# A change to a kernel

A Trainium2 kernel in Tile. Each change is traced through the code before it is run; then its result is given, and at the end why.

## The inputs

From the reference program:

~~~python
kernel_name = 'mk_adaln_ffn_d1_seqx_r4_f74301'
_drawn_inputs = setup_inputs
def setup_inputs(seed: int=0):
    np.random.seed(seed)
    _w = jnp.asarray
    def _rec_inputs():
        import jax
        import jax.numpy as jnp
        _rk = jax.random.key(seed)
        x = -1.394e-06 + 0.9999 * jax.random.normal(jax.random.fold_in(_rk, 1), (16, 256, 512), jnp.float32)
        _lenS = 256 - jax.random.randint(jax.random.fold_in(_rk, 7), (16,), 0, max(1, 256 // 4) + 1, jnp.int32)
        _lenS2 = 256 - jax.random.randint(jax.random.fold_in(_rk, 8), (16,), 0, max(1, 256 // 4) + 1, jnp.int32)
        cond_2048 = -0.00499425 + 1.0058 * jax.random.normal(jax.random.fold_in(_rk, 11), (16, 512), jnp.float32)
        return (x, cond_2048)
    x, cond_2048 = _rec_inputs()
    def _L0_cond_setup():
        import jax, jax.numpy as jnp
        import numpy as np
        B, T, D = (16, 128, 512)
        key = jax.random.key(seed)
        k0, k1, k2, k3 = jax.random.split(key, 4)
        scale = 1.0 / np.sqrt(D)
        return {'initial_state': jax.random.normal(k0, (B, D), jnp.float32), 'inputs': jax.random.normal(k1, (B, T, D), jnp.float32), 'W_ih': jax.random.normal(k2, (D, 3 * D), jnp.float32) * scale, 'W_hh': jax.random.normal(k3, (D, 3 * D), jnp.float32) * scale, 'b_ih': jnp.zeros((3 * D,), jnp.float32), 'b_hh': jnp.zeros((3 * D,), jnp.float32)}
    _L0_cond_all = _L0_cond_setup()
    _L0_cond_in = {k: v for k, v in _L0_cond_all.items() if k in ('W_ih', 'W_hh', 'b_ih', 'b_hh')}
    del _L0_cond_all
    def _L0_ffn_setup():
        import jax, jax.numpy as jnp
        import numpy as np
        IN_F, OUT_F = (512, 512)
        N_EXPERTS, RANK, TOP_K = (8, 128, 2)
        key = jax.random.key(seed)
        k_x, k_r, k_a, k_b = jax.random.split(key, 4)
        hidden_states = jax.random.normal(k_x, (4, 1024, IN_F), dtype=jnp.float32)
        router_w = jax.random.normal(k_r, (IN_F, N_EXPERTS), dtype=jnp.float32) * IN_F ** (-0.5)
        Wa = jax.random.normal(k_a, (N_EXPERTS, IN_F, RANK), dtype=jnp.float32) * IN_F ** (-0.5)
        Wb = jax.random.normal(k_b, (N_EXPERTS, RANK, OUT_F), dtype=jnp.float32) * RANK ** (-0.5)
        return {'hidden_states': hidden_states, 'router_w': router_w, 'Wa': Wa, 'Wb': Wb}
    _L0_ffn_all = _L0_ffn_setup()
    _L0_ffn_in = {k: v for k, v in _L0_ffn_all.items() if k in ('router_w', 'Wa', 'Wb')}
    del _L0_ffn_all
    return {'x': x, 'cond_2048': cond_2048, 'L0_cond_W_ih': _L0_cond_in['W_ih'], 'L0_cond_W_hh': _L0_cond_in['W_hh'], 'L0_cond_b_ih': _L0_cond_in['b_ih'], 'L0_cond_b_hh': _L0_cond_in['b_hh'], 'L0_ffn_router_w': _L0_ffn_in['router_w'], 'L0_ffn_Wa': _L0_ffn_in['Wa'], 'L0_ffn_Wb': _L0_ffn_in['Wb']}
def setup_inputs(seed=0):
    import zlib
    import numpy as np
    out = dict(_drawn_inputs(seed))
    spreads = {'L0_cond_b_ih': (0.0, 0.1), 'L0_cond_b_hh': (0.0, 0.1)}
    factors = {}
    for name, (base, spread) in spreads.items():
        noise = np.random.default_rng([zlib.crc32(name.encode()), seed]).standard_normal(out[name].shape)
        drawn = base * np.exp(spread * noise) if base else spread * noise
        out[name] = jnp.asarray(drawn.astype(out[name].dtype))
    for name, factor in factors.items():
        out[name] = (out[name] * factor).astype(out[name].dtype)
    return out
~~~

## The kernel

This version passes the check below. Parts that the changes do not touch are left out, as marked.

~~~python
from contextlib import ExitStack
import concourse.bass as bass
import concourse.tile as tile
from concourse import mybir
from concourse.masks import make_identity, make_upper_triangular
from concourse._compat import with_exitstack
FP = mybir.dt.float32
I32 = mybir.dt.int32
ORDER = mybir.DependencyInfo(
    mybir.DependencyClass.NoSync, mybir.DependencyReason.DATA
)
SYNC = mybir.DependencyInfo(
    mybir.DependencyClass.Sync, mybir.DependencyReason.DATA
)
AF = mybir.ActivationFunctionType
ALU = mybir.AluOpType
AX = mybir.AxisListType
PSUM = bass.MemoryType.PSUM
P = 128
TS = 8
CHUNKS = [6, 10, 8, 6]
LAG = 12
def keep_order(tc):
    last = {}
    for ins in list(tc.nc.cur_bb.bb.instructions):
        if ins.engine in last:
            tc.add_manual_dep(ins, last[ins.engine], ORDER, reason="order")
        last[ins.engine] = ins.name
@with_exitstack
def gru_moe_kernel(
# ... lines 31 to 38 left out
    router_w: bass.AP,
    wa: bass.AP,
    wb: bass.AP,
    out: bass.AP,
):
    nc = tc.nc
    pe, dve, act, pool, sp = nc.tensor, nc.vector, nc.scalar, nc.gpsimd, nc.sync
    B, T, D = x.shape
    E, _, R = wa.shape
    NJ = D // P
    NQ = P // 32
    NB = T // TS
    NM = TS // 2
    G = 3 * D
    HE = E // 2
    const = ctx.enter_context(tc.tile_pool(name="const", bufs=1))
    xp = ctx.enter_context(tc.tile_pool(name="xp", bufs=2))
    xtp = ctx.enter_context(tc.tile_pool(name="xtp", bufs=3))
    stp = ctx.enter_context(tc.tile_pool(name="stp", bufs=3))
    rwp = ctx.enter_context(tc.tile_pool(name="rwp", bufs=2))
    chk = ctx.enter_context(tc.tile_pool(name="chk", bufs=2))
    slb = ctx.enter_context(tc.tile_pool(name="slb", bufs=4))
    dram = ctx.enter_context(
        tc.tile_pool(name="dram", bufs=2, space=bass.MemoryType.DRAM)
    )
    dramc = ctx.enter_context(
        tc.tile_pool(name="dramc", bufs=1, space=bass.MemoryType.DRAM)
    )
    moe = ctx.enter_context(tc.tile_pool(name="moe", bufs=2))
    ps_g = ctx.enter_context(tc.tile_pool(name="ps_g", bufs=1, space=PSUM))
    ps_b = ctx.enter_context(tc.tile_pool(name="ps_b", bufs=3, space=PSUM))
    ps_r = ctx.enter_context(tc.tile_pool(name="ps_r", bufs=1, space=PSUM))
    def big(name):
        return ps_b.tile([P, 512], FP, tag="big", name=name)
    xs = {}
    def load_x(i):
        xt = xp.tile([P, NM, P], FP, tag="x", name=f"x_{i}")
        for j in range(NJ):
            for s in range(2):
                p0 = 32 * j + 16 * s
                sp.dma_start(
                    xt[p0 : p0 + B],
                    x[:, i * TS + s : (i + 1) * TS : 2, j * P : (j + 1) * P],
                )
        xs[i] = xt
    load_x(0)
    h0 = const.tile([P, P], FP, name="h0")
# ... lines 86 to 90 left out
    bias = const.tile([P, 4, P], FP, name="bias")
    bhh = const.tile([P, 2, P], FP, name="bhh")
# ... lines 93 to 101 left out
    wih = const.tile([P, NQ, G], FP, name="wih")
# ... lines 103 to 107 left out
    whh = const.tile([P, NQ, G], FP, name="whh")
# ... lines 109 to 114 left out
    wr_sb = const.tile([P, NQ, E], FP, name="wr_sb")
    wa_sb = const.tile([P, NQ, E, R], FP, name="wa_sb")
# ... lines 117 to 127 left out
    wb_sb = const.tile([P, E, D], FP, name="wb_sb")
    sp.dma_start(wb_sb, wb.rearrange("e r f -> r e f"))
    zero = const.tile([P, 512], FP, name="zero")
    pool.memset(zero, 0.0)
    ones = const.tile([P, 1], FP, name="ones")
    pool.memset(ones, 1.0)
    half = const.tile([P, 1], FP, name="half")
    pool.memset(half, 0.5)
    ident = const.tile([P, P], FP, name="ident")
    make_identity(nc, ident)
    upper = const.tile([P, P], FP, name="upper")
    make_upper_triangular(nc, upper, val=1.0, diag=False)
    ones_sq = const.tile([P, P], FP, name="ones_sq")
    pool.memset(ones_sq, 1.0)
    KM = max(CHUNKS)
    SM = max((2 * P * k + (P - 1) * E) // P for k in CHUNKS)
    pages = const.tile([P, KM], FP, name="pages")
    for k in range(KM):
        pool.memset(pages[:, k : k + 1], float(P * k))
    count = const.tile([P, SM], FP, name="count")
    for k in range(SM):
        pool.memset(count[:, k : k + 1], float(k))
    before = const.tile([P, E, E], FP, name="before")
# ... lines 151 to 153 left out
    x_slots = [
        dramc.tile([SM * P, D], FP, name=f"x_slots_{n}") for n in range(2)
# ... lines 156 to 160 left out
    def clear(n, k):
        ins = sp.dma_start(x_slots[n][k * P : (k + 1) * P, :], zero).ins
        x_users[n].append(ins.name)
    hists = []
    for n in range(3):
        hist = const.tile([P, TS, NQ, 48], FP, name=f"hist_{n}")
# ... lines 167 to 169 left out
    for n in range(2):
        pair = []
        for what in ("rn", "z"):
            g = ps_g.tile([P, 512], FP, name=f"{what}_{n}")
# ... lines 174 to 182 left out
    def seed(m):
        if m < T // 2:
            for n, b in enumerate((bias[:, 0:3, :], bias[:, 3:4, :])):
                b = b.rearrange("p g d -> p (g d)")
                ins = act.copy(banks[m % 2][n][:, 0 : b.shape[1]], b).ins
                if seeds:
                    tc.add_manual_dep(ins, seeds[-1].name, SYNC, reason="seen")
                seeds.append(ins)
    def trans_x(m):
        if m < T // 2:
            xt = xtp.tile([P, NQ, 32], FP, tag="xT", name=f"xT_{m}")
            dve.transpose(
                xt.rearrange("p q c -> p (q c)"), xs[m // NM][:, m % NM, :]
            )
            xts[m] = xt
    def gate_in(m, q, seen=None):
        w = wih[:, q, :].rearrange("p (g j d) -> p g j d", g=3, j=NJ)
        rn, zb = banks[m % 2]
        for j in range(NJ):
            pe.matmul(
                rn[32 * j : 32 * j + 32, 0 : 3 * P].rearrange(
                    "p (g d) -> p g d", g=3
                )[:, 0:3:2, :],
                lhsT=xts[m][:, q, :], rhs=w[:, 0:3:2, j, :],
                start=False, stop=(q == NQ - 1), skip_group_check=True,
            )
        for j in range(NJ):
            ins = pe.matmul(
                zb[32 * j : 32 * j + 32, 0:P],
                lhsT=xts[m][:, q, :], rhs=w[:, 1, j, :],
                start=False, stop=(q == NQ - 1), skip_group_check=True,
            ).ins
            if seen is not None and j == 0:
                tc.add_manual_dep(ins, seen.name, SYNC, reason="seen")
    def softmax(i, lg, nrm):
        rn = moe.tile([P, 1], FP, tag="rn", name=f"rn_{i}")
        dve.tensor_scalar_max(rn, nrm, 2e-12)
        dve.reciprocal(rn, rn)
        ls = moe.tile([P, E], FP, tag="ls", name=f"ls_{i}")
        dve.tensor_scalar_mul(ls, lg[:, 0:E], rn)
        mx = moe.tile([P, 1], FP, tag="mx", name=f"mx_{i}")
        dve.reduce_max(mx, ls, axis=AX.X)
        dve.tensor_scalar_mul(mx, mx, -1.0)
        ex = moe.tile([P, E], FP, tag="ex", name=f"ex_{i}")
        sm = moe.tile([P, 1], FP, tag="sm", name=f"sm_{i}")
        act.activation(ex, ls, AF.Exp, bias=mx, accum_out=sm)
        return ex, sm
    def top2(i, ex, sm, mask, cb):
        pr = moe.tile([P, 14], FP, tag="pr", name=f"pr_{i}")
        pool.memset(pr[:, E:14], 2.0)
        rs = moe.tile([P, 1], FP, tag="rs", name=f"rs_{i}")
        dve.reciprocal(rs, sm)
        dve.tensor_scalar_mul(pr[:, 0:E], ex, rs)
        m8 = moe.tile([P, 8], FP, tag="m8", name=f"m8_{i}")
        dve.max(m8, pr)
        rp = moe.tile([P, 14], FP, tag="rp", name=f"rp_{i}")
        dve.match_replace(rp, m8, pr, -1.0)
        s2 = moe.tile([P, 1], FP, tag="s2", name=f"s2_{i}")
        dve.tensor_scalar(s2, m8[:, 6:7], m8[:, 7:8], 2.0, ALU.add, ALU.mult)
        dve.reciprocal(s2, s2)
        dve.tensor_scalar(mask, rp[:, 0:E], 0.0, None, ALU.is_lt)
        dve.scalar_tensor_tensor(cb, pr[:, 0:E], s2, mask, ALU.mult, ALU.mult)
    class Chunk:
        def __init__(self, c, k):
            self.c, self.k = c, k
            self.n_slabs = (2 * P * k + (P - 1) * E) // P
            self.mask = chk.tile([P, KM + 1, E], FP, tag="mask", name=f"mask_{c}")
            self.pre = chk.tile([P, KM + 1, E], FP, tag="pre", name=f"pre_{c}")
            self.cb = chk.tile([P, KM, E], FP, tag="cb", name=f"cb_{c}")
            pool.memset(self.pre[:, 0, :], 0.0)
            pool.memset(self.mask[:, k, :], 0.0)
            self.x = x_slots[c % 2]
            self.y = dramc.tile([self.n_slabs * P, D], FP, name=f"y_slots_{c}")
            self.rows = []
            self.scatters, self.loads = [], []
        def ranks(self):
            c, k = self.c, self.k
            ps = ps_r.tile([P, 512], FP, tag="rt", name=f"rank_{c}")
            n = k * E
            pe.matmul(
                ps[:, 0 : n + E], lhsT=ones_sq,
                rhs=self.pre[:, 0 : k + 1, :].rearrange("p k e -> p (k e)"),
                start=True, stop=False,
            )
            pe.matmul(
                ps[:, 0 : n + E], lhsT=upper,
                rhs=self.mask[:, 0 : k + 1, :].rearrange("p k e -> p (k e)"),
                start=False, stop=True,
            )
            self.rank = chk.tile([P, KM + 1, E], FP, tag="rank", name=f"rk_{c}")
# ... lines 273 to 276 left out
        def places(self):
            c, k, S = self.c, self.k, self.n_slabs
            full = chk.tile([P, E, KM], FP, tag="full", name=f"full_{c}")
            dve.tensor_tensor(
                full[:, :, 0:k],
                self.rank[:, k, :, None].broadcast_to([P, E, k]),
                pages[:, None, 0:k].broadcast_to([P, E, k]),
                ALU.is_gt,
            )
            t8 = chk.tile([P, E], FP, tag="t8", name=f"t8_{c}")
            dve.reduce_sum(t8, full[:, :, 0:k], axis=AX.X)
            self.t8 = t8
        def places2(self):
            c, k, t8 = self.c, self.k, self.t8
            tri = chk.tile([P, E, E], FP, tag="tri", name=f"tri_{c}")
# ... lines 292 to 294 left out
            first = chk.tile([P, E], FP, tag="first", name=f"first_{c}")
            dve.reduce_sum(first, tri, axis=AX.X)
            slot = chk.tile([P, KM, E], FP, tag="slot", name=f"slot_{c}")
# ... lines 298 to 306 left out
        def places3(self):
            c, k, sv = self.c, self.k, self.sv
            self.hi = chk.tile([P, KM], FP, tag="hi", name=f"hi_{c}")
            dve.reduce_max(self.hi[:, 0:k], sv, axis=AX.X)
            lo = chk.tile([P, KM], FP, tag="lo", name=f"lo_{c}")
# ... lines 312 to 314 left out
            for v, what in ((self.hi, "ihi"), (lo, "ilo")):
                ix = chk.tile([P, KM], I32, tag=what, bufs=3, name=f"{what}_{c}")
# ... lines 317 to 320 left out
        def experts(self):
            c, k, S = self.c, self.k, self.n_slabs
            end = chk.tile([P, E], FP, tag="end", name=f"end_{c}")
            dve.tensor_add(end, self.first, self.t8)
            past = chk.tile([P, SM, E - 1], FP, tag="past", name=f"past_{c}")
# ... lines 326 to 331 left out
            ef = chk.tile([P, SM], FP, tag="ef", name=f"ef_{c}")
            dve.reduce_sum(ef[:, 0:S], past[:, 0:S, :], axis=AX.X)
            self.expert = chk.tile([P, SM], I32, tag="expert", name=f"expert_{c}")
            dve.tensor_copy(self.expert[:, 0:S], ef[:, 0:S])
        def weights(self):
            c, k = self.c, self.k
            eq = chk.tile([P, KM, E], FP, tag="eq", name=f"eq_{c}")
# ... lines 339 to 343 left out
            whi = chk.tile([P, KM], FP, tag="whi", bufs=3, name=f"whi_{c}")
            dve.reduce_sum(whi[:, 0:k], eq[:, 0:k, :], axis=AX.X)
            wlo = chk.tile([P, KM], FP, tag="wlo", bufs=3, name=f"wlo_{c}")
# ... lines 347 to 349 left out
        def fetch(self, k):
            ht = moe.tile([P, D], FP, tag="ht2", bufs=3, name=f"ht2_{self.c}_{k}")
            sp.dma_start(ht, self.rows[k].rearrange("b t d -> (b t) d"))
            self.ht = getattr(self, "ht", {})
            self.ht[k] = ht
        def scatter(self, k):
            for ix in self.idx:
                ins = pool.indirect_dma_start(
                    out=self.x[:, :],
                    out_offset=bass.IndirectOffsetOnAxis(ap=ix[:, k : k + 1], axis=0),
                    in_=self.ht[k][:, :],
                    in_offset=None,
                    bounds_check=SM * P - 1,
                    oob_is_err=False,
                ).ins
                key = f"scatter_{self.c}"
                if self.scatters:
                    tc.declare_no_dep(ins, group=key, reason="different slots")
                tc.add_to_no_dep_group(key, ins)
                for name in x_users[self.c % 2]:
                    tc.add_manual_dep(ins, name, SYNC, reason="slots")
                self.scatters.append(ins.name)
        def tables(self):
            k = self.k
            PE = [[] for _ in range(6)] + [[("ranks",)]]
            AFTER = [[] for _ in range(5)]
            AFTER.append([("fetch", m) for m in range(3)])
            AFTER += [
                [("places",), ("places2",)],
                [("places3",)],
                [("experts",)],
                [("weights",)],
            ]
            for m in range(k):
                if 8 + m == len(AFTER):
                    AFTER.append([])
                AFTER[8 + m].append(("scatter", m))
                if m + 3 < k:
                    AFTER[8 + m].append(("fetch", m + 3))
            PE += [[] for _ in range(len(AFTER) - len(PE))]
            self.PE, self.AFTER = PE, AFTER
    class Route:
        def __init__(self, i, hist, rows, chunk, k):
            self.i, self.hist, self.rows = i, hist, rows
            self.chunk, self.k = chunk, k
        def keep(self):
            hd = dram.tile([B, TS, D], FP, tag="H", bufs=14, name=f"H_{self.i}")
            for j in range(NJ):
                for s in range(2):
                    p0 = 32 * j + 16 * s
                    sp.dma_start(
                        hd[:, s:TS:2, j * P : (j + 1) * P],
                        self.rows[p0 : p0 + B, s:TS:2, :],
                    )
            self.chunk.rows.append(hd)
        def fetch(self):
            self.ht = moe.tile([P, D], FP, tag="ht", name=f"ht_{self.i}")
            sp.dma_start(
                self.ht, self.chunk.rows[self.k].rearrange("b t d -> (b t) d")
            )
        def logits(self):
            rt = ps_r.tile([P, 512], FP, tag="rt", name=f"rt_{self.i}")
            for q in range(NQ):
                pe.matmul(
                    rt[:, 0:E],
                    lhsT=self.hc[:, q, :], rhs=wr_sb[:, q, :],
                    start=(q == 0), stop=(q == NQ - 1),
                )
            self.rt = rt
        def gather(self):
            self.hc = moe.tile([P, NQ, P], FP, tag="hc", name=f"hc_{self.i}")
            for q in range(NQ):
                pool.tensor_copy(
                    self.hc[:, q, :].rearrange("p (b t) -> p b t", t=TS),
                    self.hist[:, :, q, 16:32].rearrange("p t b -> p b t"),
                )
        def soft0(self):
            self.lg = moe.tile([P, E], FP, tag="lgs", name=f"lg_{self.i}")
            dve.tensor_copy(self.lg, self.rt[:, 0:E])
        def norm(self):
            i = self.i
            ss = moe.tile([P, 1], FP, tag="ss", name=f"ss_{i}")
            act.activation(self.ht, self.ht, AF.Square, accum_out=ss)
            self.nrm = moe.tile([P, 1], FP, tag="nrm", name=f"nrm_{i}")
            pool.tensor_tensor(self.nrm, ss, half, ALU.pow)
        def soft1(self):
            self.ex, self.sm = softmax(self.i, self.lg, self.nrm)
        def soft2(self):
            ch, k = self.chunk, self.k
            top2(self.i, self.ex, self.sm, ch.mask[:, k, :], ch.cb[:, k, :])
            pool.tensor_add(ch.pre[:, k + 1, :], ch.pre[:, k, :], ch.mask[:, k, :])
        PE = [[], [("logits",)], [], [], [], []]
        AFTER = [
            [("keep",), ("gather",)],
            [("fetch",), ("soft0",)],
            [],
            [("norm",)],
            [("soft1",)],
            [("soft2",)],
        ]
    class Slab:
        def __init__(self, chunk, n):
            self.chunk, self.n = chunk, n
            self.name = f"{chunk.c}_{n}"
        def load(self):
            n, ch = self.n, self.chunk
            self.xg = slb.tile([P, P // 32, P], FP, tag="xg", name=f"xg_{self.name}")
            for j in range(NJ):
                ins = sp.dma_start(
                    self.xg[32 * j : 32 * j + 32],
                    ch.x[n * P : (n + 1) * P, j * P : (j + 1) * P].rearrange(
                        "(g s) d -> s g d", s=32
                    ),
                ).ins
                for name in ch.scatters:
                    tc.add_manual_dep(ins, name, SYNC, reason="slots")
                ch.loads.append(ins.name)
            if n == ch.n_slabs - 1:
                x_users[ch.c % 2] = ch.loads
        def weights(self):
            n = self.n
            e = pool.value_load(
                self.chunk.expert[0:1, n : n + 1], min_val=0, max_val=E - 1
            )
            self.wa = slb.tile([P, NQ, R], FP, tag="wag", name=f"wag_{self.name}")
            self.wb = slb.tile([P, D], FP, tag="wbg", name=f"wbg_{self.name}")
            pool.tensor_copy(
                self.wa,
                wa_sb[:, :, bass.ds(e, 1), :].rearrange("p q e r -> p (q e) r"),
            )
            pool.tensor_copy(
                self.wb, wb_sb[:, bass.ds(e, 1), :].rearrange("p e f -> p (e f)")
            )
        def turn(self):
            self.xt = slb.tile([P, NQ, P], FP, tag="xgT", bufs=2, name=f"xgT_{self.name}")
            dve.transpose(
                self.xt.rearrange("p q (g s) -> p g q s", s=32),
                self.xg.rearrange("p g (q c) -> p g q c", c=32),
            )
        def down(self):
            ps = big(f"at_ps_{self.name}")
            for q in range(NQ):
                for c in range(NJ):
                    c32 = slice(32 * c, 32 * c + 32)
                    pe.matmul(
                        ps[c32, 0:P], lhsT=self.wa[:, q, c32], rhs=self.xt[:, q, :],
                        start=(q == 0), stop=(q == NQ - 1),
                    )
            self.ps = ps
        def mid(self):
            self.at = slb.tile([P, P], FP, tag="at", bufs=2, name=f"at_{self.name}")
            act.copy(self.at, self.ps[:, 0:P])
        def up(self):
            ps = big(f"y_ps_{self.name}")
            for c in range(NJ):
                c32 = slice(32 * c, 32 * c + 32)
                pe.matmul(
                    ps[c32, :], lhsT=self.at[:, c32], rhs=self.wb,
                    start=True, stop=True,
                )
            self.ps = ps
        def store(self):
            n = self.n
            y = slb.tile([P, D], FP, tag="y", bufs=2, name=f"y_{self.name}")
            act.copy(y, self.ps)
            sp.dma_start(self.chunk.y[n * P : (n + 1) * P, :], y)
        PE = [[], [], [], [], [], [("down",)], [("up",)]]
        AFTER = [[("load",)], [], [("weights",)], [], [("turn",)], [("mid",)], [("store",)]]
    class Combine:
        def __init__(self, i, chunk, k):
            self.i, self.chunk, self.k = i, chunk, k
        def load(self):
            i, ch = self.i, self.chunk
            self.xr = moe.tile([P, D], FP, tag="xr", name=f"xr_{i}")
            sp.dma_start(self.xr, x[:, i * TS : (i + 1) * TS, :])
            self.y = []
            for n, ix in enumerate(ch.idx):
                y = slb.tile([P, D], FP, tag=f"yg{n}", bufs=2, name=f"yg_{i}_{n}")
                pool.indirect_dma_start(
                    out=y[:, :],
                    out_offset=None,
                    in_=ch.y[:, :],
                    in_offset=bass.IndirectOffsetOnAxis(
                        ap=ix[:, self.k : self.k + 1], axis=0
                    ),
                    bounds_check=ch.n_slabs * P - 1,
                    oob_is_err=False,
                )
                self.y.append(y)
        def add(self, n):
            i, k, o = self.i, self.k, self.xr
            dve.scalar_tensor_tensor(
                o, self.y[n], self.chunk.w[n][:, k : k + 1], o, ALU.mult, ALU.add
            )
            if n:
                sp.dma_start(out[:, i * TS : (i + 1) * TS, :], o)
        PE = [[], [], [], [], []]
        AFTER = [[("load",)], [], [], [("add", 0)], [("add", 1)]]
    class Moe:
        def __init__(self, i, hist):
            self.i, self.hist = i, hist
            self.ps = {}
        def prep(self):
            i = self.i
            hc = moe.tile([P, NQ, P], FP, tag="hc", name=f"hc_{i}")
            for q in range(NQ):
                pool.tensor_copy(
                    hc[:, q, :].rearrange("p (b t) -> p b t", t=TS),
                    self.hist[:, :, q, 16:32].rearrange("p t b -> p b t"),
                )
            sq = moe.tile([P, NQ, P], FP, tag="a", bufs=1, name=f"sq_{i}")
            pool.tensor_mul(sq, hc, hc)
            self.hc, self.sq = hc, sq
            self.xr = moe.tile([P, D], FP, tag="xr", name=f"xr_{i}")
            sp.dma_start(self.xr, x[:, i * TS : (i + 1) * TS, :])
        def route(self):
            i = self.i
            rt = ps_r.tile([P, 512], FP, tag="rt", name=f"rt_{i}")
            for q in range(NQ):
                pe.matmul(
                    rt[:, 0:E], lhsT=self.hc[:, q, :], rhs=wr_sb[:, q, :],
                    start=(q == 0), stop=(q == NQ - 1),
                )
            for q in range(NQ):
                pe.matmul(
                    rt[:, E : E + 1], lhsT=self.sq[:, q, :], rhs=ones,
                    start=(q == 0), stop=(q == NQ - 1),
                )
            self.rt = rt
        def soft1(self):
            i = self.i
            lg = moe.tile([P, E + 1], FP, tag="lg", name=f"lg_{i}")
            dve.tensor_copy(lg, self.rt[:, 0 : E + 1])
            nrm = moe.tile([P, 1], FP, tag="nrm", name=f"nrm_{i}")
            pool.tensor_tensor(nrm, lg[:, E : E + 1], half, ALU.pow)
            self.lg, self.nrm = lg, nrm
        def soft2(self):
            self.ex, self.sm = softmax(self.i, self.lg, self.nrm)
        def soft3(self):
            i = self.i
            mask = moe.tile([P, E], FP, tag="mask", name=f"mask_b{i}")
            self.cb = moe.tile([P, E], FP, tag="cb", name=f"cb_b{i}")
            top2(i, self.ex, self.sm, mask, self.cb)
            self.a = moe.tile([P, E, R], FP, tag="a", bufs=1, name=f"a_{i}")
            self.aT = moe.tile([P, E, P], FP, tag="aT", bufs=1, name=f"aT_{i}")
        def down(self, s, q):
            if q == 0:
                self.ps["a", s] = big(f"a_ps_{self.i}_{s}")
            for c in range(NJ):
                c32 = slice(32 * c, 32 * c + 32)
                pe.matmul(
                    self.ps["a", s][c32, :],
                    lhsT=self.hc[:, q, c32],
                    rhs=wa_sb[:, q, s * HE : (s + 1) * HE, :].rearrange(
                        "p e r -> p (e r)"
                    ),
                    start=(q == 0),
                    stop=(q == NQ - 1),
                )
        def scale(self, s):
            e4 = slice(s * HE, (s + 1) * HE)
            dve.tensor_mul(
                self.a[:, e4, :],
                self.ps.pop(("a", s)).rearrange("p (e r) -> p e r", e=HE),
                self.cb[:, e4, None].broadcast_to([P, HE, R]),
            )
        def trans(self, s):
            ps = big(f"aT_ps_{self.i}_{s}")
            for k in range(HE):
                pe.transpose(
                    ps[:, k * P : (k + 1) * P], self.a[:, s * HE + k, :], ident
                )
            self.ps["t", s] = ps
        def evict(self, s):
            act.copy(
                self.aT[:, s * HE : (s + 1) * HE, :].rearrange("p e t -> p (e t)"),
                self.ps.pop(("t", s)),
            )
        def up(self, e):
            if e == 0:
                self.ps["o"] = big(f"o_ps_{self.i}")
            for c in range(NJ):
                c32 = slice(32 * c, 32 * c + 32)
                pe.matmul(
                    self.ps["o"][c32, :],
                    lhsT=self.aT[:, e, c32],
                    rhs=wb_sb[:, e, :],
                    start=(e == 0),
                    stop=(e == E - 1),
                )
        def store(self):
            i = self.i
            dve.tensor_add(self.xr, self.ps.pop("o"), self.xr)
            sp.dma_start(out[:, i * TS : (i + 1) * TS, :], self.xr)
        PE = [
            [],
            [("route",)],
            [("down", 0, 0), ("down", 0, 1)],
            [("down", 0, 2), ("down", 0, 3)],
            [("down", 1, 0), ("down", 1, 1)],
            [("down", 1, 2), ("down", 1, 3), ("trans", 0)],
            [("trans", 1), ("up", 0), ("up", 1)],
            [("up", 2), ("up", 3)],
            [("up", 4), ("up", 5)],
            [("up", 6), ("up", 7)],
        ]
        AFTER = [
            [("prep",)],
            [("soft1",)],
            [("soft2",)],
            [("soft3",)],
            [("scale", 0)],
            [("evict", 0), ("scale", 1)],
            [("evict", 1)],
            [],
            [],
            [("store",)],
        ]
    def h_in(hist, t):
        return hist[:, t, :, 0:32] if t % 2 == 0 else hist[:, t, :, 16:48]
    def step(i, t, hT, hrow, rows):
        rn, zb = banks[(i * NM + t // 2) % 2]
        def new(what, bufs=3):
            return stp.tile([P, P], FP, tag=what, bufs=bufs, name=f"{what}_{i}_{t}")
        def w(q, j):
            return whh[:, q, :].rearrange("p (g j d) -> p g j d", g=3, j=NJ)[:, :, j, :]
        for q in range(NQ):
            for j in range(NJ):
                pe.matmul(
                    rn[32 * j : 32 * j + 32, 0 : 2 * P].rearrange(
                        "p (g d) -> p g d", g=2
                    ),
                    lhsT=hT[:, q, :], rhs=w(q, j)[:, 0:3:2, :],
                    start=False, stop=(q == NQ - 1), skip_group_check=True,
                )
        r = new("r", 4)
        act.activation(r, rn[:, 0:P], AF.Tanh, scale=0.5)
        for q in range(NQ):
            for j in range(NJ):
                pe.matmul(
                    zb[32 * j : 32 * j + 32, 0:P],
                    lhsT=hT[:, q, :], rhs=w(q, j)[:, 1, :],
                    start=False, stop=(q == NQ - 1), skip_group_check=True,
                )
        z = new("z", 4)
        seen = act.activation(z, zb[:, 0:P], AF.Tanh, scale=0.5).ins
        n = new("n")
        dve.scalar_tensor_tensor(n, r, 1.0, rn[:, P : 2 * P], ALU.add, ALU.mult)
        dve.scalar_tensor_tensor(n, n, 0.5, rn[:, 2 * P : 3 * P], ALU.mult, ALU.add)
        act.activation(n, n, AF.Tanh)
        zh = new("zh", 2)
        dve.scalar_tensor_tensor(zh, z, 1.0, hrow, ALU.add, ALU.mult)
        m = new("m", 2)
        dve.scalar_tensor_tensor(m, z, 1.0, n, ALU.subtract, ALU.mult)
        hn = rows[:, t, :]
        dve.scalar_tensor_tensor(hn, zh, 0.5, m, ALU.mult, ALU.subtract)
        hist = hists[i % 3]
        lo = 16 if t % 2 == 0 else 0
        dve.transpose(
            hist[:, t, :, lo : lo + 32], hn.rearrange("p (q c) -> p q c", q=NQ)
        )
        return h_in(hist, t), seen
    def back(hT, name):
        hrow = stp.tile([P, P], FP, tag="h", name=name)
        dve.transpose(hrow.rearrange("p (q c) -> p q c", q=NQ), hT)
        return hrow
    dve.tensor_scalar_mul(h0, h0, 2.0)
    h0T = const.tile([P, NQ, 48], FP, name="h0T")
# ... lines 718 to 727 left out
    for q in range(NQ):
        half_w = whh[:, q, :]
        if q % 2 == 0:
            dve.tensor_scalar_mul(half_w, half_w, 0.5)
        else:
            act.mul(half_w, half_w, 0.5)
    for q in range(NQ):
        gate_in(0, q)
    agents = []
    starts = {}
    end = 0
    ends = []
    for k in CHUNKS:
        end += k * TS
        ends.append(end)
    ready = [e + LAG + k for e, k in zip(ends, CHUNKS)]
    slabs = [(2 * P * k + (P - 1) * E) // P for k in CHUNKS]
    until = ready[1:] + [ready[-1] + slabs[-1]]
    def at_step(n, make):
        starts.setdefault(n, []).append(make)
    chunks = []
    for c, k in enumerate(CHUNKS):
        at_step(ends[c] - k * TS, lambda c=c, k=k: chunks.append(Chunk(c, k)))
        for n in range(slabs[c]):
            at_step(
                ready[c] + n * (until[c] - ready[c]) // slabs[c],
                lambda c=c, n=n: agents.append(Slab(chunks[c], n)),
            )
        for n in range(k):
            at_step(
                until[c] + len(Slab.PE) + 2 * n,
                lambda c=c, k=k, n=n: agents.append(
                    Combine(ends[c] // TS - k + n, chunks[c], n)
                ),
            )
    for n in range(2):
        for k in range(n_slots[n]):
            at_step(6 + k + n * n_slots[0], lambda n=n, k=k: clear(n, k))
    def advance(phase):
        for g in agents:
            if phase == 0:
                g.age = getattr(g, "age", -1) + 1
            for what, *args in (g.PE, g.AFTER)[phase][g.age]:
                getattr(g, what)(*args)
        if phase == 1:
            agents[:] = [g for g in agents if g.age + 1 < len(g.PE)]
    def new_rows(i):
        rows = rwp.tile([P, TS, P], FP, tag="rows", name=f"rows_{i}")
        dve.memset(rows[0:1, 0, 0:1], 0.0)
        return rows
    n_sparse = sum(CHUNKS)
    now = 0
    rows_next = new_rows(0)
    for i in range(NB):
        rows, rows_next = rows_next, None
        for t in range(TS):
            for make in starts.pop(now, []):
                make()
            now += 1
            m = i * NM + t // 2
            hT, seen = step(i, t, hT, hrow, rows)
            if m + 1 < T // 2:
                q = 0 if t % 2 == 0 else 2
                gate_in(m + 1, q)
                gate_in(m + 1, q + 1, seen)
            advance(0)
            hrow = back(hT, f"h_{i}_{t}")
            advance(1)
            if t % 2 == 0:
                trans_x(m + 2)
            else:
                seed(m + 2)
            if t == 3 and i + 2 < NB:
                load_x(i + 2)
            if t == TS - 2:
                rows_next = new_rows(i + 1)
        if i < n_sparse:
            ch = chunks[-1]
            k = i - (ends[ch.c] // TS - ch.k)
            agents.append(Route(i, hists[i % 3], rows, ch, k))
            if k == ch.k - 1:
                ch.tables()
                agents.append(ch)
        else:
            agents.append(Moe(i, hists[i % 3]))
    while agents or starts:
        for make in starts.pop(now, []):
            make()
        now += 1
        advance(0)
        advance(1)
    keep_order(tc)
_INS = [
# ... lines 821 to 830 left out
_OUTS = [((16, 256, 512), "float32")]
def kernel(**inputs):
# ... lines 833 to 837 left out
    nc = _bacc.Bacc("TRN2", target_bir_lowering=False, num_devices=1)
    arrays, args = {}, []
    for name in _INS:
        a = _np.ascontiguousarray(inputs[name])
        arrays[f"in_{name}_dram"] = a
        args.append(
            nc.dram_tensor(
# ... lines 845 to 847 left out
    for i, (shape, dtype) in enumerate(_OUTS):
        dt = _mybir.dt.from_np(_np.dtype(dtype))
        args.append(nc.dram_tensor(f"out_{i}_dram", shape, dt, kind="ExternalOutput").ap())
# ... lines 851 to 856 left out
~~~

## The check

Each version is built for the chip and then run in the instruction-level simulator with its race detector on. The run must end, and the outputs must be finite and agree with the reference within bounds. A version can fail by a data race, a semaphore race, a deadlock, NaN or inf, wrong values, a read of memory that it has not written, or a refusal by the build. The simulator fills memory that was never written with NaN and refuses most reads of bytes that still belong to an earlier tile. Tile gives a tile its slot at its first write; tiles of one tag take their slots in the order in which the code first writes them, while other ready work may be reordered; a deadlock over slots is found when the kernel is built.

## Change 1, to the kernel above

~~~diff
--- before.py
+++ after.py
@@ -18,8 +18,12 @@
 PSUM = bass.MemoryType.PSUM
 P = 128
 TS = 8
-CHUNKS = [6, 10, 8, 6]
-LAG = 12
+CHUNKS = [6, 10, 8, 4, 3]
+LAG = 10
+ROOM = {
+    "ps": 3, "xg": 4, "wg": 4, "xt": 2, "at": 2, "yg": 2, "xr": 3, "a": 1, "aT": 1,
+    "hc": 2, "load": 2, "copy": 1, "turn": 2,
+}
 def keep_order(tc):
     last = {}
     for ins in list(tc.nc.cur_bb.bb.instructions):
@@ -242,6 +246,11 @@
         dve.reciprocal(s2, s2)
         dve.tensor_scalar(mask, rp[:, 0:E], 0.0, None, ALU.is_lt)
         dve.scalar_tensor_tensor(cb, pr[:, 0:E], s2, mask, ALU.mult, ALU.mult)
+    class Piece:
+        def __init__(self, gap=1, cost=0.0, pe=(), then=(), takes="", gives=""):
+            self.gap, self.cost = gap, cost
+            self.pe, self.then = list(pe), list(then)
+            self.takes, self.gives = takes.split(), gives.split()
     class Chunk:
         def __init__(self, c, k):
             self.c, self.k = c, k
@@ -369,25 +378,21 @@
                 for name in x_users[self.c % 2]:
                     tc.add_manual_dep(ins, name, SYNC, reason="slots")
                 self.scatters.append(ins.name)
-        def tables(self):
+        def plan(self):
             k = self.k
-            PE = [[] for _ in range(6)] + [[("ranks",)]]
-            AFTER = [[] for _ in range(5)]
-            AFTER.append([("fetch", m) for m in range(3)])
-            AFTER += [
-                [("places",), ("places2",)],
-                [("places3",)],
-                [("experts",)],
-                [("weights",)],
-            ]
+            pieces = [
+                Piece(gap=7, cost=0.9, pe=[("ranks",)],
+                      then=[("places",), ("places2",)]),
+                Piece(then=[("places3",)]),
+                Piece(then=[("experts",)]),
+                Piece(then=[("weights",)]),
+            ] + [Piece() for _ in range(k - 2)]
+            pieces[0].then[:0] = [("fetch", m) for m in range(3)]
             for m in range(k):
-                if 8 + m == len(AFTER):
-                    AFTER.append([])
-                AFTER[8 + m].append(("scatter", m))
+                pieces[2 + m].then.append(("scatter", m))
                 if m + 3 < k:
-                    AFTER[8 + m].append(("fetch", m + 3))
-            PE += [[] for _ in range(len(AFTER) - len(PE))]
-            self.PE, self.AFTER = PE, AFTER
+                    pieces[2 + m].then.append(("fetch", m + 3))
+            return pieces
     class Route:
         def __init__(self, i, hist, rows, chunk, k):
             self.i, self.hist, self.rows = i, hist, rows
@@ -438,15 +443,15 @@
             ch, k = self.chunk, self.k
             top2(self.i, self.ex, self.sm, ch.mask[:, k, :], ch.cb[:, k, :])
             pool.tensor_add(ch.pre[:, k + 1, :], ch.pre[:, k, :], ch.mask[:, k, :])
-        PE = [[], [("logits",)], [], [], [], []]
-        AFTER = [
-            [("keep",), ("gather",)],
-            [("fetch",), ("soft0",)],
-            [],
-            [("norm",)],
-            [("soft1",)],
-            [("soft2",)],
-        ]
+        def plan(self):
+            return [
+                Piece(then=[("keep",), ("gather",)], takes="hc"),
+                Piece(cost=1.1, pe=[("logits",)], then=[("fetch",), ("soft0",)],
+                      gives="hc"),
+                Piece(gap=2, then=[("norm",)]),
+                Piece(then=[("soft1",)]),
+                Piece(then=[("soft2",)]),
+            ]
     class Slab:
         def __init__(self, chunk, n):
             self.chunk, self.n = chunk, n
@@ -486,41 +491,52 @@
                 self.xt.rearrange("p q (g s) -> p g q s", s=32),
                 self.xg.rearrange("p g (q c) -> p g q c", c=32),
             )
-        def down(self):
-            ps = big(f"at_ps_{self.name}")
-            for q in range(NQ):
+        def down(self, n):
+            if n == 0:
+                self.ps = big(f"at_ps_{self.name}")
+            for q in (2 * n, 2 * n + 1):
                 for c in range(NJ):
                     c32 = slice(32 * c, 32 * c + 32)
                     pe.matmul(
-                        ps[c32, 0:P], lhsT=self.wa[:, q, c32], rhs=self.xt[:, q, :],
-                        start=(q == 0), stop=(q == NQ - 1),
+                        self.ps[c32, 0:P], lhsT=self.wa[:, q, c32],
+                        rhs=self.xt[:, q, :], start=(q == 0), stop=(q == NQ - 1),
                     )
-            self.ps = ps
         def mid(self):
             self.at = slb.tile([P, P], FP, tag="at", bufs=2, name=f"at_{self.name}")
             act.copy(self.at, self.ps[:, 0:P])
-        def up(self):
-            ps = big(f"y_ps_{self.name}")
+        def up(self, n):
+            if n == 0:
+                self.ps = big(f"y_ps_{self.name}")
+            half = slice(n * (D // 2), (n + 1) * (D // 2))
             for c in range(NJ):
                 c32 = slice(32 * c, 32 * c + 32)
                 pe.matmul(
-                    ps[c32, :], lhsT=self.at[:, c32], rhs=self.wb,
+                    self.ps[c32, half], lhsT=self.at[:, c32], rhs=self.wb[:, half],
                     start=True, stop=True,
                 )
-            self.ps = ps
         def store(self):
             n = self.n
             y = slb.tile([P, D], FP, tag="y", bufs=2, name=f"y_{self.name}")
             act.copy(y, self.ps)
             sp.dma_start(self.chunk.y[n * P : (n + 1) * P, :], y)
-        PE = [[], [], [], [], [], [("down",)], [("up",)]]
-        AFTER = [[("load",)], [], [("weights",)], [], [("turn",)], [("mid",)], [("store",)]]
+        def plan(self):
+            return [
+                Piece(then=[("load",)], takes="xg load", gives="load"),
+                Piece(gap=2, then=[("weights",)], takes="wg copy", gives="copy"),
+                Piece(gap=2, then=[("turn",)], takes="xt turn", gives="xg turn"),
+                Piece(cost=0.43, pe=[("down", 0)], takes="ps"),
+                Piece(gap=0, cost=0.43, pe=[("down", 1)], then=[("mid",)],
+                      takes="at", gives="ps xt"),
+                Piece(cost=0.43, pe=[("up", 0)], takes="ps"),
+                Piece(gap=0, cost=0.43, pe=[("up", 1)], then=[("store",)],
+                      gives="ps wg at"),
+            ]
     class Combine:
         def __init__(self, i, chunk, k):
             self.i, self.chunk, self.k = i, chunk, k
         def load(self):
             i, ch = self.i, self.chunk
-            self.xr = moe.tile([P, D], FP, tag="xr", name=f"xr_{i}")
+            self.xr = moe.tile([P, D], FP, tag="xr", bufs=3, name=f"xr_{i}")
             sp.dma_start(self.xr, x[:, i * TS : (i + 1) * TS, :])
             self.y = []
             for n, ix in enumerate(ch.idx):
@@ -543,8 +559,12 @@
             )
             if n:
                 sp.dma_start(out[:, i * TS : (i + 1) * TS, :], o)
-        PE = [[], [], [], [], []]
-        AFTER = [[("load",)], [], [], [("add", 0)], [("add", 1)]]
+        def plan(self):
+            return [
+                Piece(then=[("load",)], takes="xr yg"),
+                Piece(gap=3, then=[("add", 0)], takes="turn", gives="turn"),
+                Piece(then=[("add", 1)], takes="turn", gives="turn xr yg"),
+            ]
     class Moe:
         def __init__(self, i, hist):
             self.i, self.hist = i, hist
@@ -560,7 +580,9 @@
             sq = moe.tile([P, NQ, P], FP, tag="a", bufs=1, name=f"sq_{i}")
             pool.tensor_mul(sq, hc, hc)
             self.hc, self.sq = hc, sq
-            self.xr = moe.tile([P, D], FP, tag="xr", name=f"xr_{i}")
+        def load(self):
+            i = self.i
+            self.xr = moe.tile([P, D], FP, tag="xr", bufs=3, name=f"xr_{i}")
             sp.dma_start(self.xr, x[:, i * TS : (i + 1) * TS, :])
         def route(self):
             i = self.i
@@ -641,30 +663,27 @@
             i = self.i
             dve.tensor_add(self.xr, self.ps.pop("o"), self.xr)
             sp.dma_start(out[:, i * TS : (i + 1) * TS, :], self.xr)
-        PE = [
-            [],
-            [("route",)],
-            [("down", 0, 0), ("down", 0, 1)],
-            [("down", 0, 2), ("down", 0, 3)],
-            [("down", 1, 0), ("down", 1, 1)],
-            [("down", 1, 2), ("down", 1, 3), ("trans", 0)],
-            [("trans", 1), ("up", 0), ("up", 1)],
-            [("up", 2), ("up", 3)],
-            [("up", 4), ("up", 5)],
-            [("up", 6), ("up", 7)],
-        ]
-        AFTER = [
-            [("prep",)],
-            [("soft1",)],
-            [("soft2",)],
-            [("soft3",)],
-            [("scale", 0)],
-            [("evict", 0), ("scale", 1)],
-            [("evict", 1)],
-            [],
-            [],
-            [("store",)],
-        ]
+        def plan(self):
+            pieces = [
+                Piece(then=[("prep",)], takes="hc a"),
+                Piece(cost=1.9, pe=[("route",)], then=[("soft1",)], gives="a"),
+                Piece(cost=0.86, pe=[("down", 0, 0)], then=[("soft2",)], takes="ps"),
+                Piece(cost=0.86, pe=[("down", 0, 1)], then=[("soft3",)], takes="a"),
+                Piece(gap=0, cost=0.86, pe=[("down", 0, 2)]),
+                Piece(gap=0, cost=0.86, pe=[("down", 0, 3)], then=[("scale", 0)],
+                      gives="ps"),
+            ] + [Piece(gap=0, cost=0.86, pe=[("down", 1, q)]) for q in range(NQ)] + [
+                Piece(cost=0.6, pe=[("trans", 0)], then=[("evict", 0)],
+                      takes="ps aT", gives="ps"),
+                Piece(cost=0.6, pe=[("trans", 1)], then=[("evict", 1)],
+                      takes="ps", gives="ps a hc"),
+            ] + [Piece(gap=0, cost=0.86, pe=[("up", e)]) for e in range(E)]
+            pieces[6].takes = ["ps"]
+            pieces[9].then, pieces[9].gives = [("scale", 1)], ["ps"]
+            pieces[12].gap, pieces[12].takes = 1, ["ps"]
+            pieces[14].then, pieces[14].takes = [("load",)], ["xr"]
+            pieces[19].then, pieces[19].gives = [("store",)], "ps aT xr".split()
+            return pieces
     def h_in(hist, t):
         return hist[:, t, :, 0:32] if t % 2 == 0 else hist[:, t, :, 16:48]
     def step(i, t, hT, hrow, rows):
@@ -735,42 +754,85 @@
         gate_in(0, q)
     agents = []
     starts = {}
-    end = 0
-    ends = []
-    for k in CHUNKS:
-        end += k * TS
-        ends.append(end)
+    room = dict(ROOM)
+    ends = [TS * sum(CHUNKS[: c + 1]) for c in range(len(CHUNKS))]
     ready = [e + LAG + k for e, k in zip(ends, CHUNKS)]
-    slabs = [(2 * P * k + (P - 1) * E) // P for k in CHUNKS]
-    until = ready[1:] + [ready[-1] + slabs[-1]]
+    n_slabs = [(2 * P * k + (P - 1) * E) // P for k in CHUNKS]
     def at_step(n, make):
         starts.setdefault(n, []).append(make)
+    def begin(agent, rank, by=None):
+        agent.place, agent.by = rank, by
+        agent.todo = agent.plan()
+        agent.since = now
+        agents.append(agent)
+        agents.sort(key=lambda a: a.place)
     chunks = []
+    def slabs(c):
+        ch = chunks[c]
+        by = ready[c + 1] + 5 if c + 1 < len(CHUNKS) else T + 2
+        ch.left = n_slabs[c]
+        for n in range(n_slabs[c]):
+            begin(Slab(ch, n), 1 + c, by)
+    def combines(ch):
+        k0 = ends[ch.c] // TS - ch.k
+        for n in range(ch.k):
+            at_step(
+                now + 1 + n * (3 if now < T - TS else 1),
+                lambda n=n: begin(Combine(k0 + n, ch, n), 8),
+            )
     for c, k in enumerate(CHUNKS):
         at_step(ends[c] - k * TS, lambda c=c, k=k: chunks.append(Chunk(c, k)))
-        for n in range(slabs[c]):
-            at_step(
-                ready[c] + n * (until[c] - ready[c]) // slabs[c],
-                lambda c=c, n=n: agents.append(Slab(chunks[c], n)),
-            )
-        for n in range(k):
-            at_step(
-                until[c] + len(Slab.PE) + 2 * n,
-                lambda c=c, k=k, n=n: agents.append(
-                    Combine(ends[c] // TS - k + n, chunks[c], n)
-                ),
-            )
+        at_step(ready[c], lambda c=c: slabs(c))
     for n in range(2):
         for k in range(n_slots[n]):
             at_step(6 + k + n * n_slots[0], lambda n=n, k=k: clear(n, k))
-    def advance(phase):
-        for g in agents:
-            if phase == 0:
-                g.age = getattr(g, "age", -1) + 1
-            for what, *args in (g.PE, g.AFTER)[phase][g.age]:
-                getattr(g, what)(*args)
-        if phase == 1:
-            agents[:] = [g for g in agents if g.age + 1 < len(g.PE)]
+    credit = 0.0
+    def choose():
+        nonlocal credit
+        rates = {}
+        for a in agents:
+            if a.by is not None:
+                rates[a.by] = rates.get(a.by, 0.0) + sum(p.cost for p in a.todo)
+        credit += sum(r / max(1, by - now) for by, r in rates.items())
+        credit = min(credit, 1.3) if now <= T else 3.5
+        spent = 0.0
+        picked = []
+        stuck = set()
+        for a in agents:
+            gap = now - a.since
+            while a.todo and a.todo[0].gap <= gap:
+                p = a.todo[0]
+                key = (a.place, len(a.todo)) if a.place else None
+                if key in stuck or any(room[x] < 1 for x in p.takes):
+                    break
+                if p.cost and a.by is not None:
+                    if spent + p.cost > 0.5 and credit < 0.5 * p.cost:
+                        break
+                    credit -= p.cost
+                spent += p.cost
+                for x in p.takes:
+                    room[x] -= 1
+                picked.append((a, p))
+                a.todo.pop(0)
+                a.since = now
+                gap = 0
+            if a.todo and a.place:
+                stuck.add((a.place, len(a.todo)))
+        return picked
+    def advance(phase, picked):
+        for a, p in picked:
+            for what, *args in (p.then if phase else p.pe):
+                getattr(a, what)(*args)
+            if phase:
+                for x in p.gives:
+                    room[x] += 1
+        if phase:
+            for a in [a for a in agents if not a.todo]:
+                agents.remove(a)
+                if isinstance(a, Slab):
+                    a.chunk.left -= 1
+                    if not a.chunk.left:
+                        combines(a.chunk)
     def new_rows(i):
         rows = rwp.tile([P, TS, P], FP, tag="rows", name=f"rows_{i}")
         dve.memset(rows[0:1, 0, 0:1], 0.0)
@@ -790,9 +852,10 @@
                 q = 0 if t % 2 == 0 else 2
                 gate_in(m + 1, q)
                 gate_in(m + 1, q + 1, seen)
-            advance(0)
+            picked = choose()
+            advance(0, picked)
             hrow = back(hT, f"h_{i}_{t}")
-            advance(1)
+            advance(1, picked)
             if t % 2 == 0:
                 trans_x(m + 2)
             else:
@@ -804,18 +867,18 @@
         if i < n_sparse:
             ch = chunks[-1]
             k = i - (ends[ch.c] // TS - ch.k)
-            agents.append(Route(i, hists[i % 3], rows, ch, k))
+            begin(Route(i, hists[i % 3], rows, ch, k), 0)
             if k == ch.k - 1:
-                ch.tables()
-                agents.append(ch)
+                begin(ch, 0)
         else:
-            agents.append(Moe(i, hists[i % 3]))
+            begin(Moe(i, hists[i % 3]), 10 + i, T + 4)
     while agents or starts:
         for make in starts.pop(now, []):
             make()
         now += 1
-        advance(0)
-        advance(1)
+        picked = choose()
+        advance(0, picked)
+        advance(1, picked)
     keep_order(tc)
 _INS = [
     "x",
~~~

### Trace

1. Hunks, in order.
- `CHUNKS = [6, 10, 8, 4, 3]`, `LAG = 10`, `ROOM`: five chunks over 31 blocks, and counters for tags.
- `Piece`: gap, cost, `takes`, `gives`.
- `Chunk.plan` replaces `tables`: ranks, places, scatters, fetches.
- `Route.plan`: tag `hc`.
- `Slab.down(n)` and `up(n)`: one `big` bank each, in two halves.
- `Slab.plan`: `xg`, `wag`/`wbg`, `xgT`, `at`, `big`.
- `Combine`: `xr` with `bufs=3`, tags `yg0` and `yg1`.
- `Moe`: own `load`, 20 pieces, tags `a`, `aT`, `hc`, `big`, `xr`.
- Scheduler: `begin`, `slabs`, `combines`, `choose`, `advance`, and the loops that call them.

2. Chunk arithmetic. `ends` = 48, 128, 192, 224, 248; `ready` = 64, 148, 210, 238, 261; slabs = 19, 27, 23, 15, 13. `SM` stays 27 and `KM` stays 10, so constants and `x_slots` keep their sizes. Block 27 ends at now=224, and chunk 4 is made in the next iteration, so block 27 still picks chunk 3. Block 28 gets k = 28-(31-3) = 0, block 30 gets k=2 and starts the chunk agent. Only block 31 is a `Moe`.

3. Route and Chunk timing. `begin` sets `since=8(i+1)`, and pieces run 1, 2, 4, 5 and 6 steps later, as in the old ages. The chunk does `ranks` at +7, `places3` at +8, `experts` at +9, `weights` at +10, and scatter m at +9+m. Does k=3 overrun the list? It has 4+1=5 pieces, and the last index used is 2+2=4. Scatter 0 is in `pieces[2]`, behind `places3` in `pieces[1]`, so `idx` exists. `fetch` m+3 comes after scatter m, so three `ht2` slots suffice. The last scatter is at e+8+k and the first slab load at e+k+11, so `ch.scatters` is complete.

4. Can a Route be held back until its `hist` is overwritten? It takes `hc` (room 2) for two steps, once in eight, and the only other user is the Moe after 256. `gather` therefore runs at +1, before hist i%3 comes round.

5. Room against real slots. `choose` takes at the start of a step, and `gives` is added only after the `then` calls of phase 1. The count is never more generous than code order. `xg` is given after `turn`, `wg` after `up(1)`, `xt` after `down(1)`, `ps` after `mid` or `store`, `at` after `up(1)`. The limits 4, 4, 2, 3, 2 equal the bufs. `load`, `copy` and `turn` are only limits per step.

6. Can the planner lock up, slabs holding `ps` at `down(1)` for want of `at` while others hold `at` and want `ps`? That needs two slabs past `down(1)` and three behind them holding all banks. The step in which a slab takes `at` also gives its `ps` back, and next step that slab is visited before those behind it. Across chunks, lower `place` goes first and was begun earlier; every slab needs the same rooms and cost, so a later chunk does not overtake at load. The key `(place, len(todo))` keeps order inside a chunk. The Moe needs no room to get from `down(0,1)` to its `ps` give. No cycle is found.

7. PSUM in the split matmuls. `down(0)` does q=0,1, with `start` only at q=0; `down(1)` does q=2,3 in the same `self.ps`. `up(0)` writes columns 0..255 and `up(1)` columns 256..511, both with `start=True`. Does the second start harm the first half? The Trainium skill's PSUM page says `first_mm` clears bits over the bank and quadrants, not data; the first half is finished and accumulates nothing more. The 256 fp32 columns are within one bank. `half` in `up` is local; `norm` still sees the constant tile. Banks total 4+3+1=8, unchanged.

8. Moe. Pieces 3 to 9 may fall in one step: phase 0 issues the downs, phase 1 then `soft3`, which makes `self.a`, and `scale` 0 and 1. `trans(0)` has gap 1, so `a` is written. `up(0)` has gap 1 after `evict(1)`. `load` sits in piece 14 and `store` in 19, in that order even in one step. `sq` on tag `a` is released after `route`, before piece 3 takes `a`.

9. Tags that no room covers. `expert` has two slots: expert_4 is written at 257, so every chunk 2 `weights` must be issued earlier. Chunk 2 runs 23 slabs from 210 with credit capped at 1.3, about three pieces of 0.43 a step, and `wg` occupied at least five steps (0.8 slab a step). At roughly 0.65 to 0.7 slab a step the last copies come near 246 to 250. That holds with several steps spare. expert_3 at 233 needs chunk 1, due about 215.

10. `ihi`, `ilo`, `whi`, `wlo` have three slots. ihi_4 is written at 256 and whi_4 at 258. Chunk 1's slabs aim at `ready[2] + 5` = 215; its tenth Combine begins about 28 steps later, near 244, loads near 245 and adds near 249. `yg` allows two Combines of five steps each, enough for one every three steps. This closes with about seven steps spare, an estimate rather than a count.

11. `x_users`. Chunk 3 scatters from 233 and chunk 1's last load is before 215; chunk 4 scatters from 257 and chunk 2's last load is near 245. The lists are the current ones. Combines begin only after `ch.left` is 0, so all rows of `y` have their stores issued. Their `at_step` times are in the future and are popped.

12. SBUF, since `xr` adds 2048 bytes. Per partition, small tiles rounded to 32:
- const: 108928;
- xp 4096, xtp 1536, stp 18 x 512 = 9216, rwp 8192: 131968 so far;
- slb: 8192x3 + 4096 + 1024 + 4096 + 8192 = 41984, giving 173952;
- moe: a, aT, hc, ht 4096 each, ht2 6144, xr 6144 = 28672, small tags 1216, giving 203840;
- chk: 3840x2 + 12x64 = 8448, giving 212288.

The Trainium skill's SBUF page gives about 208 KiB usable. About 540 bytes remain over the printed tiles. Is `sv` one more tile? `dve.reduce_max(self.hi[:, 0:k], sv, axis=AX.X)` uses it unsliced, which suits a view of `slot`; its definition is left out, as are other lines of places2, ranks and weights. 640 bytes more would not fit.

13. Names. `now` and `credit` are bound before `begin` and `choose` run; the list `slabs` becomes a function and its users move to `n_slabs`. `n_slots` is in left-out lines. No new operand touches PSUM from Pool.

14. Weighing. No fault is certain. The first risk is the build's space total, the second a late `weights` or Combine against the slots of chunk 4, which would be a deadlock. The riskiest new access is the Combine's read of chunk 1's `ihi` near the write of ihi_4, closed by `by = ready[c + 1] + 5` together with the spacing of 3. The forecast is a pass.

Verdict before the run: it passes the check (chance of passing: 68 in 100).

### Result

The version passed the check. It also gave the right result on a Trainium2 chip.

## Why change 1 passed

A near version read memory that it had not written, or went out of bounds:

~~~text
RuntimeError: Attempt to read data for sbuf tensor pre_0_325 (id: 34) accessed memory that's partially uninitialized
~~~

From that version to this one:

~~~diff
--- before.py
+++ after.py
@@ -19,8 +19,8 @@
 P = 128
 TS = 8
-CHUNKS = [6, 10, 8, 5]
+CHUNKS = [6, 10, 8, 4, 3]
 LAG = 10
 ROOM = {
-    "ps": 3, "xg": 4, "wg": 4, "xt": 2, "at": 2, "yg": 2, "xr": 2, "a": 1, "aT": 1,
+    "ps": 3, "xg": 4, "wg": 4, "xt": 2, "at": 2, "yg": 2, "xr": 3, "a": 1, "aT": 1,
     "hc": 2, "load": 2, "copy": 1, "turn": 2,
 }
@@ -382,5 +382,5 @@
             k = self.k
             pieces = [
-                Piece(gap=6, cost=0.9, pe=[("ranks",)],
+                Piece(gap=7, cost=0.9, pe=[("ranks",)],
                       then=[("places",), ("places2",)]),
                 Piece(then=[("places3",)]),
@@ -537,5 +537,5 @@
         def load(self):
             i, ch = self.i, self.chunk
-            self.xr = moe.tile([P, D], FP, tag="xr", name=f"xr_{i}")
+            self.xr = moe.tile([P, D], FP, tag="xr", bufs=3, name=f"xr_{i}")
             sp.dma_start(self.xr, x[:, i * TS : (i + 1) * TS, :])
             self.y = []
@@ -583,5 +583,5 @@
         def load(self):
             i = self.i
-            self.xr = moe.tile([P, D], FP, tag="xr", name=f"xr_{i}")
+            self.xr = moe.tile([P, D], FP, tag="xr", bufs=3, name=f"xr_{i}")
             sp.dma_start(self.xr, x[:, i * TS : (i + 1) * TS, :])
         def route(self):
~~~

The easiest place to break is when `ranks` runs against the last Route's `soft2`. Both agents begin at the same `now`, say e.

The Route's gaps 1, 1, 2, 1, 1 put `soft2` at e+6, in `then`. There `pool.tensor_add(ch.pre[:, k + 1, :], ...)` writes the chunk's last `pre` row, and `top2` writes its last mask row. `ranks` is a `pe` entry that reads `self.pre[:, 0 : k + 1, :]`, and `advance(0, picked)` traces `pe` before `advance(1, picked)` traces `then`.

With `gap=6` the reading matmul is therefore traced at e+6, ahead of the writer in that same step. Tile draws its dependencies from the traced order, so nothing makes the read wait. For chunk 0, rows 0 to 5 of `pre` are written and row 6 is not. That fits "sbuf tensor pre_0_325 ... partially uninitialized". The message names no reader; in the printed code the `ones_sq` matmul is the only one that reads row 6, since `soft2` reads only rows 0 to 5.

`gap=7` puts `ranks` at e+7, one step after the writer. The old table had the same distance: `("ranks",)` at `PE` index 6 and `soft2` at `AFTER` index 5.

The rule comes from the code's phase order. The message confirms the unwritten bytes.

The trace in hindsight. The forecast was right. Step 3 supplied the deciding numbers, Route pieces up to +6 and `ranks` at +7, and step 4 showed that a Route is not held back. Neither compared the two for `pre` and mask or noted that `pe` precedes `then`, so the real margin of one step went unnamed.

Step 8 is false: "Pieces 3 to 9 may fall in one step". Those are seven pieces of 0.86. After T `credit` is set to 3.5 each step, and four pieces leave 0.06, below 0.43, so at most four are picked.

Steps 9 and 10 rested on estimated slab rates, and step 12 partly on left-out chunk lines, `sv` among them. The pass settles that the build fits and that no slot deadlock occurs; it does not confirm the estimated steps.

To carry over. When a static schedule is rewritten as gaps with two phases per step, compute for each cross-agent tile the step and phase of its last writer and first reader. A reader in the earlier phase must be at least one step later than the writer.
